# A change to a kernel

A Trainium2 kernel in raw Bass. Each change is traced through the code before it is run; then its result is given, and at the end why.

## The inputs

From the reference program:

~~~python
kernel_name = 'mk_perceiver_d2_seqx_r4_04de15'
~~~

The reference program's inputs, by name, type and shape:

~~~text
x: float32 [1, 256, 512]
ctx_2048: float32 [1, 4096, 512]
L0_xattn_ln_w: float32 [512]
L0_xattn_ln_b: float32 [512]
L0_xattn_wq: float32 [2048, 512]
L0_xattn_wq_scale: float32 []
L0_xattn_q_in_scale: float32 [512]
L0_xattn_wqx: float32 [2048, 512]
L0_xattn_wqx_scale: float32 []
L0_xattn_qx_in_scale: float32 [512]
L0_xattn_wk: float32 [1024, 512]
L0_xattn_wk_scale: float32 []
L0_xattn_k_in_scale: float32 [512]
L0_xattn_wv: float32 [1024, 512]
L0_xattn_wv_scale: float32 []
L0_xattn_v_in_scale: float32 [512]
L0_xattn_w_kv_x: float32 [2048, 512]
L0_xattn_qln_w: float32 [128]
L0_xattn_qln_b: float32 [128]
L0_xattn_kln_w: float32 [128]
L0_xattn_kln_b: float32 [128]
L0_xattn_qxln_w: float32 [128]
L0_xattn_qxln_b: float32 [128]
L0_xattn_kxln_w: float32 [128]
L0_xattn_kxln_b: float32 [128]
L0_xattn_wproj: float32 [512, 4096]
L0_xattn_proj_w_scale: float32 []
L0_xattn_proj_in_scale: float32 []
L0_xattn_proj_smooth: float32 [4096]
L0_attn_W_Q: float32 [16, 128, 512]
L0_attn_W_K: float32 [16, 128, 512]
L0_attn_W_V: float32 [16, 128, 512]
L0_attn_W_O: float32 [16, 512, 128]
L0_ffn_gate_w: float32 [2048, 512]
L0_ffn_up_w: float32 [2048, 512]
L0_ffn_down_w: float32 [512, 2048]
L1_xattn_Wq: float32 [512, 512]
L1_xattn_bq: float32 [512]
L1_xattn_Wkv: float32 [512, 1024]
L1_xattn_bkv: float32 [1024]
L1_xattn_Wp: float32 [512, 512]
L1_xattn_bp: float32 [512]
L1_attn_wq: float32 [2048, 512]
L1_attn_wk: float32 [512, 512]
L1_attn_wv: float32 [512, 512]
L1_attn_wo: float32 [512, 2048]
L1_ffn_gate_w: float32 [32, 512]
L1_ffn_w_gate_up: float32 [32, 512, 704]
L1_ffn_w_down: float32 [32, 352, 512]
L1_ffn_ws_gate_up: float32 [512, 1408]
L1_ffn_ws_down: float32 [704, 512]
~~~

## The kernel

This version passes the check below. Parts that the changes do not touch are left out, as marked.

~~~python
from contextlib import ExitStack
import concourse.bass as bass
import numpy as np
from concourse import mybir
F32 = mybir.dt.float32
BF16 = mybir.dt.bfloat16
U8 = mybir.dt.uint8
U16 = mybir.dt.uint16
U32 = mybir.dt.uint32
ALU = mybir.AluOpType
ACT = mybir.ActivationFunctionType
AX = mybir.AxisListType
P = 128
# ... lines 14 to 32 left out
CAP = 96
# ... lines 34 to 37 left out
BATCH = 4
# ... lines 39 to 43 left out
        self.memory = ExitStack()
# ... lines 45 to 224 left out
def wide_cross_attention_stage(nc, C, ctxT, s_ctx, wkv_dram, qxT, vecs, inv_smooth, cat):
# ... lines 226 to 230 left out
    with Stage(nc, "wide") as st:
# ... lines 232 to 253 left out
        bank = [st.ps(f"head{h}", [P, 2, TOK]) for h in range(2)]
        o, r = ([bank[h][:, k, :] for h in range(2)] for k in range(2))
# ... lines 256 to 789 left out
def ffn_stage(nc, C, xn, weights, x):
    NF = 4
    with Stage(nc, "ffn") as st:
# ... lines 793 to 804 left out
        names = "dequantised turned copied gate_up exp used down dve"
        s_q, s_t, s_c, s_g, s_e, s_u, s_dn, s_dve = (st.sem(n) for n in names.split())
        steps = [(f, t) for f in range(NF) for t in range(NT)]
        with nc.Block() as block:
# ... lines 809 to 828 left out
            def _(act):
# ... lines 830 to 835 left out
                for n, (f, t) in enumerate(steps):
                    act.wait_ge(s_g, n + 1)
# ... lines 838 to 844 left out
            def _(pe):
# ... lines 846 to 852 left out
                def gate_up(n):
# ... lines 854 to 861 left out
                    mm.then_inc(s_g, 1)
# ... lines 863 to 872 left out
                for n in range(len(steps)):
                    gate_up(n)
# ... lines 875 to 1581 left out
                        dve.wait_ge(s_s, g * HG + h + 1 + 1)
                        dve.wait_ge(s_o, g * HG + max(h - 1, 0) + 1)
                        dve.tensor_tensor(sc[h % 2][:, :, :], psc[h % 2][:, :, :], decay[:, h, :, :], ALU.mult).then_inc(s_sd, 1)
                    rotate(0)
                    rotate(1)
                    rotate(2)
                    fade(0)
                    rotate(3)
                    fade(1)
                    rotate(4)
                    fade(2)
                    fade(3)
                    assert chain.n == PER, chain.n
                dve.wait_ge(s_acc, NH + 1)
                for t in range(NT):
                    dve.tensor_tensor(x[:, t, :], x[:, t, :], acc[t][:, :], ALU.add)
SILU_LINKS = 3
def silu_product(dve, link, e, gate, up, out):
    link(dve.tensor_scalar(e, e, 1.0, None, ALU.add))
    link(dve.reciprocal(e, e))
    link(dve.tensor_tensor(e, e, gate, ALU.mult))
    return dve.tensor_tensor(out, e, up, ALU.mult)
def experts_stage(nc, C, A, x, out):
    NW = 5
    NB = NE // BATCH
    TILES = [(e, f0, m) for e in range(2) for f0, m in F_TILES]
    W = P + 2 * NE
    with Stage(nc, "moe") as st:
        gw = st.sb("gw", [P, KC, NE])
        earlier = st.sb("earlier", [P, 2, P])
        before = st.sb("before", [P, NE, NE])
        limits = st.sb("limits", [P, EG + NE])
        stats = st.sb("stats", [P, NT, 6])
        mv = st.sb("mv", [P, NT, 2])
        veps = st.sb("veps", [P, NT])
        std = st.sb("std", [P, NT])
        rstd = st.sb("rstd", [P, NT])
        xn = st.sb("xn", [P, NT, DM])
        xhi = st.sb("xn_high", [P, NT, DM], F32R)
        xlo = st.sb("xn_low", [P, NT, DM], F32R)
        xT = st.sb("xT", [P, KC, TOK])
        logits = st.sb("logits", [P, NT, NE])
        best = st.sb("best", [P, NT, EG])
        wins = st.sb("wins", [P, NT, NE, NE])
        rows = st.sb("rows", [P, NT, NE])
        cols = st.sb("cols", [P, NT, NE])
        keep = st.sb("keep", [P, NT, EG])
        top = st.sb("top", [P, NT, NE])
        peak = st.sb("peak", [P, NT])
        prob = st.sb("prob", [P, NT, NE])
        total = st.sb("total", [P, NT])
        inv = st.sb("inv", [P, NT])
        valid = st.sb("valid", [P, NT, NE])
        slot = st.sb("slot", [P, NT, NE])
        places = st.sb("places", [P, CAP])
        table = st.sb("table", [P, NT, W], F32R)
        picks = st.sb("picks", [P, NB, NT, BATCH, CAP], F32R)
        both = [st.sb(f"both{n}", [P, 2, TOK]) for n in range(6)]
        shid = [st.sb(f"shared_hid{n}", [P, TOK]) for n in range(6)]
        wgu = [st.sb(f"gate_up{i}", [P, KC, 2 * EI]) for i in range(NW)]
        wd = [st.sb(f"down{i}", [P, 3, DM]) for i in range(NW)]
        xb = [st.sb(f"xb{b}", [P, KC, BATCH, CAP]) for b in range(2)]
        sig = [st.sb(f"sig{b}", [P, 3, CAP]) for b in range(2)]
        hid = [st.sb(f"hid{b}", [P, 3, CAP]) for b in range(2)]
        puts = [st.sb(f"puts{b}", [CAP, NT, P], F32R) for b in range(2)]
        coef = [st.sb(f"coef{b}", [CAP, 1]) for b in range(2)]
        yhi = [st.sb(f"y_high{b}", [CAP, DM], F32R) for b in range(2)]
        ylo = [st.sb(f"y_low{b}", [CAP, DM], F32R) for b in range(2)]
        acc = [st.ps(f"acc{t}", [P, DM]) for t in range(NT)]
        bank = [st.ps(f"bank{i}", [P, DM]) for i in range(4)]
        py = st.ps("py", [P, DM])
        misc = st.ps("misc", [P, DM])
        gate = [bank[b][:, 0:3 * CAP].rearrange("p (j n) -> p j n", n=CAP) for b in range(2)]
        up = [bank[2 + b][:, 0:3 * CAP].rearrange("p (j n) -> p j n", n=CAP) for b in range(2)]
        sgu = [bank[i][:, :].rearrange("p (z n) -> p z n", z=2) for i in range(4)]
        turned = [b[:, :].rearrange("p (k n) -> p k n", k=2) for b in (py, misc)]
        plog = acc[0][:, 0:NT * NE].rearrange("p (t e) -> p t e", t=NT)
        ppos = acc[1][:, 0:NT * NE].rearrange("p (t e) -> p t e", t=NT)
        piece = misc[:, 0:BATCH * CAP]
        placed = misc[0:CAP, 0:NT * W].rearrange("p (t w) -> p t w", t=NT)
# ... lines 1662 to 1671 stand in the diff
        with nc.Block() as block:
            @block.sync
            def _(sp):
                def load_gate_up(i):
                    if i >= NW:
                        if i - NW < 2:
                            sp.wait_ge(s_sgu, 3 * (i - NW) + 3)
                        else:
                            sp.wait_ge(s_gu, i - NW - 2 + 1)
                    e = NE + i if i < 2 else i - 2
                    sp.dma_start(wgu[i % NW][:, :, :], A["m_gu"][e]).then_inc(s_w[i % NW], 16)
                def load_down(i):
                    if i >= NW:
                        if i - NW < 2:
                            sp.wait_ge(s_sdn, 3 * (i - NW) + 3)
                        else:
                            sp.wait_ge(s_dn, i - NW - 2 + 1)
                    e = NE + i if i < 2 else i - 2
                    sp.dma_start(wd[i % NW][:, 0:2, :], A["m_down_a"][e]).then_inc(s_wd[i % NW], 16)
                    sp.dma_start(wd[i % NW][0:96, 2, :], A["m_down_b"][e]).then_inc(s_wd[i % NW], 16)
                sp.dma_start(gw[:, :, :], A["m_gate"]).then_inc(s_in, 16)
                sp.dma_start(earlier[:, :, :], A["earlier"]).then_inc(s_in, 16)
                sp.dma_start(before[:, :, :], A["before"]).then_inc(s_in, 16)
                sp.dma_start(limits[:, :], A["limits"]).then_inc(s_in, 16)
                for i in range(2):
                    load_gate_up(i)
                for i in range(2, NE + 2):
                    load_gate_up(i)
                    load_down(i - 2)
                load_down(NE)
                load_down(NE + 1)
                for t in range(NT):
                    sp.wait_ge(s_add, t + 1)
                    sp.dma_start(out[:, t, :], x[:, t, :]).then_inc(s_out, 16)
                sp.wait_ge(s_out, 16 * NT)
            @block.gpsimd
            def _(pool):
                pool.iota(places[:, :], [[1, CAP]], channel_multiplier=0, allow_small_or_imprecise_dtypes=True).then_inc(s_c, 1)
                for t in range(NT):
                    pool.tensor_copy(table[:, t, 0:P], C["ident"][:, :]).then_inc(s_c, 1)
                pool.wait_ge(s_xhi, 1)
                pool.tensor_tensor(xlo[:, :, :], xn[:, :, :], xhi[:, :, :].bitcast(F32), ALU.subtract).then_inc(s_xlo, 1)
            @block.tensor
            def _(pe):
                pe.wait_ge(s_norm, 1)
                for kc in range(KC):
                    for t in range(NT):
                        mm = pe.transpose(turned[kc // 2][:, kc % 2, t * P:(t + 1) * P], xn[:, t, kc * P:(kc + 1) * P], C["ident"][:, :])
                    if kc % 2:
                        mm.then_inc(s_tp, 1)
                def shared_gate_up(n):
                    e, f0, m = TILES[n]
                    pe.wait_ge(s_w[e], 16)
                    if n >= 4:
                        pe.wait_ge(s_sk, n - 3)
                    for z in range(2):
                        for kc in range(KC):
                            mm = pe.matmul(sgu[n % 4][0:m, z, :], wgu[e][:, kc, z * EI + f0:z * EI + f0 + m], xT[:, kc, :],
                                           start=(kc == 0), stop=(kc == KC - 1))
                    mm.then_inc(s_sgu, 1)
                def shared_down(n):
                    e, f0, m = TILES[n]
                    pe.wait_ge(s_wd[e], 32)
                    pe.wait_ge(s_shid, n + 1)
                    for t in range(NT):
                        mm = pe.matmul(acc[t][:, :], shid[n][0:m, t * P:(t + 1) * P], wd[e][0:m, n % 3, :],
                                       start=(n == 0), stop=False, skip_group_check=True)
                    mm.then_inc(s_sdn, 1)
                def gather(q, kc):
                    n = KC * q + kc
                    if kc == 0:
                        pe.wait_ge(s_pick, q + 1)
                    pe.wait_ge(s_xb, n)
                    if n >= KC + 1:
                        pe.wait_ge(s_puts, n - KC)
                    for z, part in enumerate((xhi, xlo)):
                        for t in range(NT):
                            mm = pe.matmul(piece, part[:, t, kc * P:(kc + 1) * P], picks[:, q, t, :, :].rearrange("p a n -> p (a n)"),
                                           start=(z == 0 and t == 0), stop=(z == 1 and t == NT - 1))
                    mm.then_inc(s_g, 1)
                def gate_up(e):
                    i, loads = item(e)
                    q = e // BATCH
                    pe.wait_ge(s_w[i], 16 * loads)
                    pe.wait_ge(s_xb, KC * q + KC)
                    if e >= 2:
                        pe.wait_ge(s_h, e - 1)
                    for z, dst in enumerate((gate[e % 2], up[e % 2])):
                        for j, (f0, m) in enumerate(F_TILES):
                            for kc in range(KC):
                                mm = pe.matmul(dst[0:m, j, :], wgu[i][:, kc, z * EI + f0:z * EI + f0 + m], xb[q % 2][:, kc, e % BATCH, :],
                                               start=(kc == 0), stop=(kc == KC - 1))
                    mm.then_inc(s_gu, 1)
                def place(e):
                    pe.wait_ge(s_xb, min(KC + 1 + e, NB * KC))
                    if e >= 1:
                        pe.wait_ge(s_puts, e)
                    for t in range(NT):
                        mm = pe.matmul(placed[:, t, :], picks[:, e // BATCH, t, e % BATCH, :], table[:, t, :], start=True, stop=True)
                    mm.then_inc(s_pl, 1)
                def down(e):
                    i, loads = item(e)
                    pe.wait_ge(s_wd[i], 32 * loads)
                    pe.wait_ge(s_h, e + 1)
                    if e >= 1:
                        pe.wait_ge(s_yl, e)
                    for j, (f0, m) in enumerate(F_TILES):
                        mm = pe.matmul(py[0:CAP, :], hid[e % 2][0:m, j, :], wd[i][0:m, j, :], start=(j == 0), stop=(j == 2))
                    mm.then_inc(s_dn, 1)
                def bring_back(e):
                    pe.wait_ge(s_yl, e + 1)
                    for t in range(NT):
                        for part in (yhi, ylo):
                            mm = pe.matmul(acc[t][:, :], puts[e % 2][:, t, :], part[e % 2][:, :], start=False, stop=False,
                                           skip_group_check=True)
                    mm.then_inc(s_ret, 1)
                pe.wait_ge(s_in, 64)
                pe.wait_ge(s_xT, 2)
                for t in range(NT):
                    for kc in range(KC):
                        mm = pe.matmul(plog[:, t, :], xT[:, kc, t * P:(t + 1) * P], gw[:, kc, :], start=(kc == 0), stop=(kc == KC - 1))
                mm.then_inc(s_mm, 1)
                for n in range(4):
                    shared_gate_up(n)
                pe.wait_ge(s_top, 1)
                pe.matmul(ppos[:, 0, :], earlier[:, 0, :], top[:, 0, :], start=True, stop=True)
                pe.matmul(ppos[:, 1, :], earlier[:, 1, :], top[:, 0, :], start=True, stop=False)
                pe.matmul(ppos[:, 1, :], earlier[:, 0, :], top[:, 1, :], start=False, stop=True).then_inc(s_pos, 1)
                shared_gate_up(4)
                shared_gate_up(5)
                pe.wait_ge(s_xhi, 1)
                pe.wait_ge(s_xlo, 1)
                pe.wait_ge(s_c, 3)
                pe.wait_ge(s_cf, 1)
# ... lines 1806 to 1812 stand in the diff
                for e in range(NE):
                    if e + 1 < NE:
                        gate_up(e + 1)
                    place(e)
                    if e >= 1:
                        bring_back(e - 1)
                    down(e)
                    if (e + 1) // BATCH + 1 < NB:
                        gather((e + 1) // BATCH + 1, (e + 1) % BATCH)
                bring_back(NE - 1)
            @block.scalar
            def _(act):
                act.wait_ge(s_var, 1)
                act.activation(std[:, :], veps[:, :], ACT.Sqrt).then_inc(s_std, 1)
                act.wait_ge(s_norm, 1)
                act.copy(xhi[:, :, :], xn[:, :, :]).then_inc(s_xhi, 1)
                act.wait_ge(s_tp, 2)
                act.copy(xT[:, 2:4, :], turned[1]).then_inc(s_xT, 1)
                def keep_shared(n):
                    e, f0, m = TILES[n]
                    act.wait_ge(s_sgu, n + 1)
                    act.activation(shid[n][0:m, :], sgu[n % 4][0:m, 0, :], ACT.Exp, scale=-1.0)
                    act.copy(both[n][0:m, :, :], sgu[n % 4][0:m, :, :]).then_inc(s_sk, 1)
                def keep_gathered(n):
                    act.wait_ge(s_g, n + 1)
                    q, kc = divmod(n, KC)
                    if q >= 2:
                        act.wait_ge(s_gu, BATCH * (q - 1))
                    act.copy(xb[q % 2][:, kc, :, :].rearrange("p a n -> p (a n)"), piece).then_inc(s_xb, 1)
                def exponential(e):
                    act.wait_ge(s_gu, e + 1)
                    if e >= 2:
                        act.wait_ge(s_h, e - 1)
                    act.activation(sig[e % 2][:, :, :], gate[e % 2], ACT.Exp, scale=-1.0).then_inc(s_sig, 1)
                def high(e):
                    act.wait_ge(s_dn, e + 1)
                    act.wait_ge(s_coef, e + 1)
                    if e >= 2:
                        act.wait_ge(s_ret, e - 1)
                    act.activation(yhi[e % 2][:, :], py[0:CAP, :], ACT.Copy, scale=coef[e % 2][:, 0:1]).then_inc(s_yh, 1)
                for n in range(3):
                    keep_shared(n)
                act.wait_ge(s_sh, 1)
                act.activation(prob[:, :, :], logits[:, :, :], ACT.Exp).then_inc(s_e, 1)
                for n in range(3, 6):
# ... lines 1858 to 1864 stand in the diff
                        exponential(e + 1)
                    high(e)
                    if KC + 1 + e < NB * KC:
                        keep_gathered(KC + 1 + e)
            @block.vector
            def _(dve):
                link = Chain(dve, s_dve).after
                for t in range(NT):
                    link(dve.bn_stats(stats[:, t, :], x[:, t, :]))
                    link(dve.bn_aggr(mv[:, t, :], stats[:, t, :]))
                dve.tensor_scalar(veps[:, :], mv[:, :, 1], EPS, None, ALU.add).then_inc(s_var, 1)
                dve.wait_ge(s_std, 1)
                link(dve.reciprocal(rstd[:, :], std[:, :]))
                for t in range(NT):
                    ins = dve.tensor_scalar(xn[:, t, :], x[:, t, :], mv[:, t, 0:1], rstd[:, t:t + 1], ALU.subtract, ALU.mult)
                ins.then_inc(s_norm, 1)
                dve.wait_ge(s_tp, 1)
                dve.tensor_copy(xT[:, 0:2, :], turned[0]).then_inc(s_xT, 1)
                def chosen(values, n, limit, dst):
                    mine = values.unsqueeze(3).to_broadcast([P, NT, n, n])
                    theirs = values.unsqueeze(2).to_broadcast([P, NT, n, n])
                    w = wins[:, :, 0:n, 0:n]
                    link(dve.tensor_tensor(w, theirs, mine, ALU.is_ge))
                    link(dve.tensor_tensor(w, w, before[:, 0:n, 0:n].unsqueeze(1).to_broadcast([P, NT, n, n]), ALU.mult))
                    dve.tensor_reduce(rows[:, :, 0:n], w, AX.X, ALU.add)
                    link(dve.tensor_reduce(cols[:, :, 0:n], w.rearrange("p t i j -> p t j i"), AX.X, ALU.add))
                    link(dve.tensor_tensor(rows[:, :, 0:n], rows[:, :, 0:n], cols[:, :, 0:n], ALU.subtract))
                    link(dve.tensor_tensor(dst, rows[:, :, 0:n], limit.unsqueeze(1).to_broadcast([P, NT, n]), ALU.is_lt))
                dve.wait_ge(s_in, 64)
                dve.wait_ge(s_mm, 1)
                lg = logits[:, :, :].rearrange("p t (g e) -> p t g e", g=EG)
                link(dve.tensor_copy(logits[:, :, :], plog))
                link(dve.tensor_reduce(best[:, :, :], lg, AX.X, ALU.max))
                chosen(best[:, :, :], EG, limits[:, 0:EG], keep[:, :, :])
                link(dve.tensor_tensor(lg, lg, keep[:, :, :].unsqueeze(3).to_broadcast([P, NT, EG, NE // EG]), ALU.mult))
                link(dve.tensor_reduce(peak[:, :], logits[:, :, :], AX.X, ALU.max))
                chosen(logits[:, :, :], NE, limits[:, EG:], top[:, :, :])
                dve.sem_inc(s_top, 1)
                dve.tensor_tensor(logits[:, :, :], logits[:, :, :], peak[:, :].unsqueeze(2).to_broadcast([P, NT, NE]),
                                  ALU.subtract).then_inc(s_sh, 1)
                dve.wait_ge(s_pos, 1)
                link(dve.scalar_tensor_tensor(out=valid[:, :, :], in0=ppos, scalar=CAP - 0.5, in1=top[:, :, :],
                                              op0=ALU.is_lt, op1=ALU.mult))
                link(dve.scalar_tensor_tensor(out=slot[:, :, :], in0=ppos, scalar=NO_SLOT, in1=valid[:, :, :],
                                              op0=ALU.subtract, op1=ALU.mult))
                link(dve.tensor_scalar(slot[:, :, :], slot[:, :, :], NO_SLOT, None, ALU.add))
                dve.wait_ge(s_c, 3)
                def pick(q):
                    for t in range(NT):
                        ins = dve.tensor_tensor(picks[:, q, t, :, :], places[:, :].unsqueeze(1).to_broadcast([P, BATCH, CAP]),
                                                slot[:, t, BATCH * q:BATCH * (q + 1)].unsqueeze(2).to_broadcast([P, BATCH, CAP]),
                                                ALU.is_equal)
                    ins.then_inc(s_pick, 1)
                pick(0)
                dve.wait_ge(s_e, 1)
                link(dve.tensor_reduce(total[:, :], prob[:, :, :], AX.X, ALU.add))
                link(dve.reciprocal(inv[:, :], total[:, :]))
                link(dve.scalar_tensor_tensor(out=prob[:, :, :], in0=prob[:, :, :], scalar=16.0,
                                              in1=inv[:, :].unsqueeze(2).to_broadcast([P, NT, NE]), op0=ALU.mult, op1=ALU.mult))
                for t in range(NT):
                    pairs = table[:, t, P:].rearrange("p (e z) -> p e z", z=2)
                    link(dve.tensor_copy(pairs[:, :, 0], prob[:, t, :]))
                    ins = dve.tensor_tensor(pairs[:, :, 1], prob[:, t, :], pairs[:, :, 0].bitcast(F32), ALU.subtract)
                ins.then_inc(s_cf, 1)
                pick(1)
# ... lines 1930 to 1939 stand in the diff
                        dve.wait_ge(s_dn, e - 1)
                    silu_product(dve, link, sig[e % 2][:, :, :], gate[e % 2], up[e % 2], hid[e % 2][:, :, :]).then_inc(s_h, 1)
                def keep_places(e):
                    dve.wait_ge(s_pl, e + 1)
                    if e >= 2:
                        dve.wait_ge(s_ret, e - 1)
                    dve.tensor_reduce(coef[e % 2][:, :], placed[:, :, P + 2 * e:P + 2 * e + 2], AX.XY, ALU.add).then_inc(s_coef, 1)
                    dve.tensor_copy(puts[e % 2][:, :, :], placed[:, :, 0:P]).then_inc(s_puts, 1)
                def low(e):
                    dve.wait_ge(s_yh, e + 1)
                    dve.scalar_tensor_tensor(out=ylo[e % 2][:, :], in0=py[0:CAP, :], scalar=coef[e % 2][:, 0:1],
                                             in1=yhi[e % 2][:, :].bitcast(F32), op0=ALU.mult, op1=ALU.subtract).then_inc(s_yl, 1)
                hidden(0)
                for e in range(NE):
                    if e % BATCH == 0 and e // BATCH + 2 < NB:
                        pick(e // BATCH + 2)
                    keep_places(e)
                    if e + 1 < NE:
                        hidden(e + 1)
                    low(e)
                dve.wait_ge(s_ret, NE)
                for t in range(NT):
                    dve.tensor_tensor(x[:, t, :], x[:, t, :], acc[t][:, :], ALU.add).then_inc(s_add, 1)
def build_last(nc, C, A, x, out):
    with ExitStack() as memory:
        xT = memory.enter_context(nc.sbuf_tensor("xT4", [P, KC, TOK], F32))
        layernorm_stage(nc, "ln4", C, x, xT)
        decay_attention_stage(nc, C, xT, A, x)
    experts_stage(nc, C, A, x, out)
def arrange(inputs):
    A = {}
    x = {k: np.asarray(v) for k, v in inputs.items()}
    def columns(v):
        return v.reshape(-1, P).T
    def turned(w, cols):
        return w.reshape(-1, cols, w.shape[1] // P, P).transpose(0, 3, 2, 1)
    def everywhere(v):
        return np.broadcast_to(v.reshape(1, -1), (P, v.size))
    A["x"] = x["x"].reshape(NT, P, DM).transpose(1, 0, 2)
    A["ctxT"] = x["ctx_2048"].reshape(SC, KC, P).transpose(2, 1, 0)
    n = "L0_xattn_"
    A["ln2"] = np.stack([columns(x[n + "ln_w"]), columns(x[n + "ln_b"])], 1)
    A["in_scales"] = np.stack([columns(x[n + k + "_in_scale"]) for k in ("q", "qx", "k", "v")], 1)
    A["scales"] = np.concatenate([everywhere(x[n + k]) for k in (
        "wq_scale", "wqx_scale", "wk_scale", "wv_scale", "proj_in_scale", "proj_w_scale")], 1)
    A["head_vecs"] = np.stack([x[n + k + s] for k in ("qln", "kln", "qxln", "kxln") for s in ("_w", "_b")], 1)
    A["smooth"] = columns(x[n + "proj_smooth"])
    for k in ("wq", "wqx", "wk", "wv"):
        A[k] = turned(x[n + k], 512)
    kv = x[n + "w_kv_x"].reshape(2, NG, D, KC, P)
    A["wkvx"] = kv.transpose(1, 4, 3, 0, 2).reshape(NG, P, KC, 2 * D)
    A["wproj"] = x[n + "wproj"].reshape(DM, 8, 4, P).transpose(1, 3, 2, 0)
    w = np.stack([x["L0_attn_W_" + k] for k in "QKV"])
    A["wqkv0"] = w.reshape(3, NH // 2, 2 * D, KC, P).transpose(1, 4, 0, 3, 2)
    A["wo0"] = x["L0_attn_W_O"].reshape(NH // 2, 2, DM, D).transpose(0, 3, 1, 2)
    gate_up = np.concatenate([x["L0_ffn_gate_w"], x["L0_ffn_up_w"]], 0).reshape(32, P, DM)
    down = x["L0_ffn_down_w"].reshape(4, P, 4, DM).transpose(2, 0, 1, 3).reshape(16, P, DM)
    A["ffn_units"] = np.concatenate([gate_up, down], 0)
    A["x_wq"] = x["L1_xattn_Wq"].reshape(KC, P, DM).transpose(1, 0, 2)
    A["x_bq"] = everywhere(x["L1_xattn_bq"])
    A["x_wkv"] = x["L1_xattn_Wkv"].reshape(KC, P, 2, 4, P).transpose(3, 1, 0, 2, 4).reshape(4, P, KC, 2 * P)
    bkv = x["L1_xattn_bkv"].reshape(2, 4, P)
    A["x_bk"] = np.broadcast_to(bkv[0][:, None, :], (4, P, P))
    A["x_bv"] = bkv[1][:, :, None]
    A["x_wp"] = x["L1_xattn_Wp"].reshape(KC, P, DM).transpose(1, 0, 2)
    A["x_bp"] = everywhere(x["L1_xattn_bp"])
    A["d_wq"] = turned(x["L1_attn_wq"], 512)
    A["d_wkv"] = np.concatenate([turned(x["L1_attn_wk"], D), turned(x["L1_attn_wv"], D)], 3)
    A["d_wo"] = x["L1_attn_wo"].reshape(DM, 4, 4, D).transpose(1, 3, 2, 0)
    A["m_gate"] = x["L1_ffn_gate_w"].reshape(NE, KC, P).transpose(2, 1, 0)
    ws = x["L1_ffn_ws_gate_up"].reshape(DM, 2, 2, EI).transpose(2, 0, 1, 3).reshape(2, DM, 2 * EI)
    A["m_gu"] = np.concatenate([x["L1_ffn_w_gate_up"], ws], 0).reshape(NEA, KC, P, 2 * EI).transpose(0, 2, 1, 3)
    down = np.concatenate([x["L1_ffn_w_down"], x["L1_ffn_ws_down"].reshape(2, EI, DM)], 0)
    A["m_down_a"] = down[:, 0:2 * P].reshape(NEA, 2, P, DM).transpose(0, 2, 1, 3)
    A["m_down_b"] = down[:, 2 * P:]
    A.update(constants())
    return {k: np.ascontiguousarray(v) for k, v in A.items()}
def constants():
    C = {}
    inv_freq = 1.0 / 10000.0 ** (np.arange(0, D, 2, dtype=np.float32) / np.float32(D))
# ... lines 2020 to 2372 left out
~~~

## The check

Each version is built for the chip and then run in the instruction-level simulator with its race detector on. The run must end, and the outputs must be finite and agree with the reference within bounds. A version can fail by a data race, a semaphore race, a deadlock, NaN or inf, wrong values, a read of memory that it has not written, or a refusal by the build. The simulator fills memory that was never written with NaN and refuses most reads of bytes that still belong to an earlier tile.

## Change 1, to the kernel above

~~~diff
--- before.py
+++ after.py
@@ -1662,10 +1662,10 @@
         s_w = [st.sem(f"gate_up_loaded{i}") for i in range(NW)]
         s_wd = [st.sem(f"down_loaded{i}") for i in range(NW)]
         names = ("tables loaded_tables var std normed turned xT high low logits top shifted exp positions slots coefs picks "
-                 "shared_gate_up shared_kept shared_hid shared_down cleared gathered xb gate_up sig hidden placed puts coef "
+                 "shared_gate_up shared_kept shared_hid shared_down gathered xb gate_up sig hidden placed puts coef "
                  "down y_high y_low returned added stored dve pool")
         (s_c, s_in, s_var, s_std, s_norm, s_tp, s_xT, s_xhi, s_xlo, s_mm, s_top, s_sh, s_e, s_pos, s_slot, s_cf, s_pick,
-         s_sgu, s_sk, s_shid, s_sdn, s_clr, s_g, s_xb, s_gu, s_sig, s_h, s_pl, s_puts, s_coef,
+         s_sgu, s_sk, s_shid, s_sdn, s_g, s_xb, s_gu, s_sig, s_h, s_pl, s_puts, s_coef,
          s_dn, s_yh, s_yl, s_ret, s_add, s_out, s_dve, s_pool) = (st.sem(n) for n in names.split())
         def item(e):
             return (e + 2) % NW, (e + 2) // NW + 1
@@ -1806,7 +1806,7 @@
                 for kc in range(KC):
                     gather(0, kc)
                 gather(1, 0)
-                pe.wait_ge(s_clr, 1)
+                pe.wait_ge(s_sk, 6)
                 gate_up(0)
                 for n in range(6):
                     shared_down(n)
@@ -1858,7 +1858,6 @@
                     keep_shared(n)
                 for n in range(KC + 1):
                     keep_gathered(n)
-                act.wait_ge(s_clr, 1)
                 exponential(0)
                 for e in range(NE):
                     if e + 1 < NE:
@@ -1930,10 +1929,6 @@
                 for n, (e, f0, m) in enumerate(TILES):
                     dve.wait_ge(s_sk, n + 1)
                     silu_product(dve, link, shid[n][0:m, :], both[n][0:m, 0, :], both[n][0:m, 1, :], shid[n][0:m, :]).then_inc(s_shid, 1)
-                    if n == 5:
-                        for b in range(4):
-                            ins = dve.memset(bank[b][96:P, 2 * CAP:3 * CAP], 0.0)
-                        ins.then_inc(s_clr, 1)
                 def hidden(e):
                     dve.wait_ge(s_sig, e + 1)
                     if e >= 2:
~~~

### Trace

1. The hunks, in order.
- Hunk 1 drops the name "cleared" and the variable `s_clr`.
- Hunk 2 (PE) replaces `pe.wait_ge(s_clr, 1)` by `pe.wait_ge(s_sk, 6)` before `gate_up(0)`; it touches `s_sk` and `bank[0..3]`.
- Hunk 3 (ACT) removes `act.wait_ge(s_clr, 1)` before `exponential(0)`.
- Hunk 4 (DVE) removes four memsets of `bank[b][96:P, 2*CAP:3*CAP]`, columns 192..287, and the increment of `s_clr`.

2. Names. The string loses one word and the tuple one variable, at the same position: `shared_down gathered` pairs with `s_sdn, s_g`. The three uses of `s_clr` all go in the diff, so the unpacking stays aligned.

3. Can `s_sk >= 6` be met? `keep_shared(n)` runs for n = 0..2 and 3..5, each ending `.then_inc(s_sk, 1)`, which gives 6. `keep_shared(5)` waits `s_sgu >= 6`, which `shared_gate_up(5)` gives earlier in the PE stream. ACT then runs `keep_gathered`, whose increments PE's `gather` calls need. The old `s_clr` itself came after `dve.wait_ge(s_sk, 6)`, so the new wait is weaker and adds no cycle. All increments come from ACT, one per tile, so value 6 names the copy of n = 5.

4. Does `gate_up(0)` overwrite a bank still being read? It writes `gate[0]` = `bank[0]` and `up[0]` = `bank[2]`; `gate_up(1)` writes `bank[1]` and `bank[3]`. The earlier readers are the Exp and the copy in `keep_shared`, of `sgu[n % 4]`: bank 0 for n = 0 and 4, bank 1 for 1 and 5, bank 2 for 2, bank 3 for 3. The increment sits on the copy, the later instruction of ACT's queue, which the Trainium skill, "PSUM — Partial Sum Buffer", states is strict FIFO. The DVE's shared `silu_product` reads `both[n]` and `shid[n]`, both SBUF. With the memsets gone, DVE first touches the banks in `hidden(0)`, behind `dve.wait_ge(s_sig, e + 1)`. `pe.wait_ge(s_sk, 6)` closes this suspicion.

5. Does `exponential(0)` lose an order it needs? It keeps `act.wait_ge(s_gu, e + 1)`, so it follows `gate_up(0)`. The removed wait ordered it after the memset, which no longer exists. Its output `sig[0]` has no earlier user.

6. Which bytes did the memsets cover? `F_TILES` is defined in lines left out. The printed loads give its shape: `wd[..][:, 0:2, :]` and `wd[..][0:96, 2, :]`, so m = 128, 128, 96 for j = 0, 1, 2. `gate_up` writes `dst[0:m, j, :]`, so for j = 2 partitions 96..127, columns 192..287 are not written by it. Both `act.activation(sig[e % 2][:, :, :], gate[e % 2], ACT.Exp, scale=-1.0)` and `silu_product(..., gate[e % 2], up[e % 2], hid[e % 2][:, :, :])` read all 128 partitions.

7. Who else writes that corner, under the same tensor? `sgu[i]` views `bank[i]` as `p (z n)` with z = 2. `turned` splits a DM-wide row in 2 and is indexed by `t * P`; the `ppos` matmuls and `s_c >= 3` (one iota plus NT copies) give NT = 2, TOK = 256, DM = 512. So `shared_gate_up(n)` writes `bank[n % 4][0:m, 0:512]`.
- n = 0: bank 0, m = 128.
- n = 1: bank 1, m = 128.
- n = 2: bank 2, m = 96.
- n = 3: bank 3, m = 128.
- n = 4: bank 0, m = 128.
- n = 5: bank 1, m = 96; partitions 96..127 still hold n = 1's result.

Banks 0, 1 and 3 hold finite written data in the corner. Bank 2 has only n = 2, partitions 0..95.

8. Is bank 2's corner written before its first read? `gate_up(0)` writes `up[0][0:128, 0]` (columns 0..95), `[0:128, 1]` (96..191) and `[0:96, 2]` (192..287). `start=True` clears written-bits and leaves data untouched, as the same page states. Nothing in this stage writes `bank[2][96:128, 192:288]`. `hidden(0)` reaches `dve.tensor_tensor(out, e, up, ALU.mult)` with `up = up[0]`, whose access pattern includes those 32 × 96 elements. `bank2` is a fresh `st.ps` tensor of stage "moe", and earlier stages allocate PSUM tensors of their own (`head{h}`, `psc`, `acc`). The bytes are either never written or still an earlier tile's.

9. How does it show? The product lands in `hid[0][96:128, 2, :]`, and `down` reads only `hid[e % 2][0:m, j, :]` with m = 96, so the garbage would not reach `out`. The fault is the read itself. If the bytes belong to an earlier tile, the simulator refuses the read; if they were never written, it is a read of memory that the kernel has not written. Which earlier tensor sat at that address is decided in lines left out.

10. Remaining places. The stale corner of `gate[0]` is a finite gate pre-activation from n = 4, and `gate[1]`'s comes from n = 1. Exp of their negatives is the computation `keep_shared` already did on those values. `gate_up(0)` may now run during the DVE's shared silu chain, but the two share no bytes. `shared_down` still waits on `s_shid`.

11. Weighing. The semaphores and bank orders close at steps 3 to 5. The read of `bank[2][96:128, 192:288]` in `hidden(0)` occurs on every schedule and is the first fault met, since `exponential(0)` reads only written bank 0. The forecast is a failure by a read of unwritten or stale PSUM.

Verdict before the run: it reads memory that it has not written, or goes out of bounds (chance of passing: 10 in 100).

### Result

The version read memory that it had not written, or went out of bounds.

~~~text
RuntimeError: Attempt to read data for psum tensor moe_bank2 (id: 79) accessed memory that's potentially conflicting with
  - decay_psc1 (line 49, 
~~~

## Trying a fix

Step 8 found it: `moe_bank2` is `bank[2]`, whose partitions 96..127, columns 192..287 `hidden(0)` reads through `up[0]`; `decay_psc1` is the earlier tensor there. The message is cut. Only this corner lost its sole writer; step 7 covers banks 0, 1 and 3.

~~~diff
--- before.py
+++ after.py
@@ -1879,4 +1879,5 @@
                 ins.then_inc(s_norm, 1)
                 dve.wait_ge(s_tp, 1)
+                dve.memset(bank[2][96:P, 2 * CAP:3 * CAP], 0.0)
                 dve.tensor_copy(xT[:, 0:2, :], turned[0]).then_inc(s_xT, 1)
                 def chosen(values, n, limit, dst):
~~~

The memset gives bank 2's corner its missing write. The following DVE copy increments `s_xT`, and PE needs both increments through `pe.wait_ge(s_xT, 2)` before its first matmul into any bank, so no new semaphore is needed. Later linked DVE work separates it from `hidden(0)`. No later matmul writes the corner's data. The remaining risk is how the checker treats stale corners in banks 1 and 3, which `hidden(1)` has yet to read. Chance of passing: 90 in 100.

The patched version passed the check.

The pass confirms that bank 2's corner was the missing write and that the checker accepts the leftover corners of banks 0, 1 and 3. The patched version keeps `pe.wait_ge(s_sk, 6)` in place of the wait on `s_clr`, so the pass covers that wait too. The patched version was not run on a chip. The patch cures the fault: the DVE writes zeros before the existing `s_xT` increment, adds no wait, and gives up only the removal of one of the four memsets.

## Why change 1 failed

The deciding rule is the check's own: most reads of bytes that still belong to an earlier tile are refused, this one among them, whether or not the values are used. The only reader of that corner in this stage is `dve.tensor_tensor(out, e, up, ALU.mult)`, first in `hidden(0)`. Before the change, `dve.memset(bank[b][96:P, 2 * CAP:3 * CAP], 0.0)` protected it.

On a chip (not run) the same read should not change the outputs; only the checker objects. The Trainium skill, "PSUM — Partial Sum Buffer", states that bytes a matmul skips keep old data and stay readable, and the product lands in partitions 96..127 of `hid`, which `down` skips through `hid[e % 2][0:m, j, :]`.

The trace in hindsight. Steps 7 and 8 decided it. Step 10 is false in part: "a finite gate pre-activation" and "the computation `keep_shared` already did". `sgu` splits at column 256, so columns 192..255 hold gate values and 256..287 hold up values, which `keep_shared` does not pass to Exp. The patched version leaves those values in banks 0, 1 and 3 and passes. Step 6 inferred the left-out `F_TILES`, and step 7 inferred NT, TOK and DM; the runs agree with both. The message settles step 9's doubt in favour of an earlier tensor's bytes. The patched version zeroes that corner of bank 2.

To carry over. When a memset over part of a tensor is removed, list which partitions and columns the remaining instructions write before each read, for PSUM bank by bank, and compare that with the full access pattern of every later reader. A bank whose last columns only short tiles write is the one to test.
